# A change to a kernel

A Trainium2 kernel in raw Bass. Each change is traced through the code before it is run; then its result is given, and at the end why.

## The inputs

From the reference program:

~~~python
kernel_name = 'mk_macaron_d1_jaxref_r8_8325b7'
~~~

The reference program's inputs, by name, type and shape:

~~~text
L0_attn_x: float32 [32, 256, 128]
L0_attn_A_log: float32 [128, 16]
L0_attn_B_param: float32 [128, 16]
L0_attn_C_param: float32 [128, 16]
L0_attn_log_dt: float32 [128]
L0_attn_in_w: float32 [256, 128]
L0_attn_in_b: float32 [256]
L0_attn_out_w: float32 [128, 128]
L0_attn_out_b: float32 [128]
L0_attn_ln_g: float32 [128]
L0_attn_ln_b: float32 [128]
L0_ffn_gamma_x: float32 [128]
L0_ffn_gamma_slot: float32 [128]
L0_ffn_slot_embeds: float32 [8, 64, 128]
L0_ffn_w1: float32 [128, 512]
L0_ffn_w2: float32 [512, 128]
~~~

## The kernel

This version passes the check below. Parts that the changes do not touch are left out, as marked.

~~~python
import math
from contextlib import ExitStack
import concourse.bass as bass
from concourse import mybir
F32 = mybir.dt.float32
F32R = mybir.dt.float32r
F16 = mybir.dt.float16
BF16 = mybir.dt.bfloat16
ALU = mybir.AluOpType
ACT = mybir.ActivationFunctionType
AX = mybir.AxisListType.X
P = 128
LN_EPS = 1e-5
RMS_EPS = 1e-12
LOG_A_MIN = math.log(1e-8)
DT_MIN, DT_MAX = 1e-4, 1.0
CLIP = 10.0
HALF = 4096.0
WIDE = 32768.0
def macaron_kernel(nc, x_in, A_log, B_param, C_param, log_dt, in_w, in_b, out_w, out_b,
                   ln_g, ln_b, gamma_x, gamma_slot, slot_embeds, w1, w2, out):
    NB, SEQ, D = x_in.shape
    TT = SEQ // P
    NT = NB * TT
    NS = A_log.shape[1]
    SLOTS = slot_embeds.shape[0] * slot_embeds.shape[1]
    ST = SLOTS // P
    HID = w1.shape[1]
    HT = HID // P
    assert D == P and TT == 2 and ST == 4 and HT == 4 and NB % 2 == 0
    CH = 8
    NCH = D // CH
    RING = 6
    LAG0 = SEQ // 2 - 1
    KP = 384
    XCH = 8
    XB = NB // XCH
    x_dram = x_in.rearrange("b (h p) d -> p (b h) d", p=P)
    out_dram = out.rearrange("b (h p) d -> p (b h) d", p=P)
    resp_dram = nc.dram_tensor("resp_dram", [D, 2, KP], F16, kind="Internal")
    ctx = ExitStack()
    with ctx:
        def sb(name, shape, dt=F32, where=ctx):
            return where.enter_context(nc.sbuf_tensor(name, shape, dt))
        def psum(name, shape):
            return ctx.enter_context(nc.psum_tensor(name, shape, F32))
        def sem(name):
            return ctx.enter_context(nc.semaphore(name))
        x = sb("x", [P, NT, D])
        ident = sb("ident", [P, P])
# ... lines 51 to 80 left out
        upd = sb("upd", [P, TT, D])
        sig = sb("sig", [P, TT, D])
        rsig = sb("rsig", [P, TT, D])
        xn = sb("xn", [P, 2, TT, D + 1], F32)
        xTh = sb("xTh", [P, 2, SEQ], F32R)
        xTl = sb("xTl", [P, 2, SEQ], F32R)
        E_c = sb("E_c", [P, TT, SLOTS], F32)
        E_d = sb("E_d", [P, TT, SLOTS], F32)
        E_cTh = sb("E_cTh", [P, 2, ST, SEQ], F16)
        E_cTl = sb("E_cTl", [P, 2, ST, SEQ], F16)
        slots_n = sb("slots_n", [P, ST, D], F32)
        sTh = sb("sTh", [P, SLOTS], F32R)
        sTl = sb("sTl", [P, SLOTS], F32R)
        hT = sb("hT", [P, HT, SLOTS], F32)
        proch = sb("proch", [P, ST, D], F16)
        procl = sb("procl", [P, ST, D], F16)
        cscale = sb("cscale", [P, 1])
        colmax = sb("colmax", [P, ST], F32)
        ncolmax = sb("ncolmax", [P, ST], BF16)
        rowmax = sb("rowmax", [P, TT], F32)
        nrowmax = sb("nrowmax", [P, TT], F32)
        rowsum = sb("rowsum", [P, 2, TT], F32)
        rrow = sb("rrow", [P, TT], F32)
        hrrow = sb("hrrow", [P, 2, TT], F32)
        rslot = sb("rslot", [P, 2, 2], F32)
        setup = ExitStack()
        raw_w1 = sb("raw_w1", [P, HID], F32, setup)
        raw_se = sb("raw_se", [P, ST, D], F32, setup)
        raw_in = sb("raw_in", [P, 2, D], F32, setup)
# ... lines 110 to 156 left out
        oscale = sb("oscale", [P, 1], F32, setup)
        brep = sb("brep", [P, 2 * D], F32, setup)
        setup.close()
        toep = sb("toep", [P, RING, CH, 2, SEQ], F16)
        res, resb, yg, updc = xc, xm, mT[:, SEQ:].rearrange("p (h d) -> p h d", h=TT), sig
        bankL = psum("bankL", [P, TT, SLOTS])
        bankT = psum("bankT", [P, 2, 512])
        bankH = psum("bankH", [P, 2, 512])
        bankM = psum("bankM", [P, 2, 512])
        LT = bankT[:, :, :].rearrange("p a (s t) -> p (a s) t", t=SEQ)
        SC = 130
        slot_ps = bankH[:, :, 0:2 * SC].rearrange("p a (s c) -> p a s c", c=SC)
        w_se, w_g, w_w1, w_w2, w_ssm, w_io = (sem(n) for n in ("w_se", "w_g", "w_w1", "w_w2", "w_ssm", "w_io"))
        x_in_s = [sem(f"x_in{c}") for c in range(XCH)]
        consts = sem("consts")
        dve_seq = sem("dve_seq")
        pool_seq = sem("pool_seq")
        se_sum, se_floor, se_scale, se_row = (sem(n) for n in ("se_sum", "se_floor", "se_scale", "se_row"))
        seT_ps, se_s, w1h_s, w1_s = (sem(n) for n in ("seT_ps", "se_s", "w1h_s", "w1_s"))
        wsum_s, bound_ps, b2_s, rb_s, w2_s = (sem(n) for n in ("wsum_s", "bound_ps", "b2_s", "rb_s", "w2_s"))
        bias_s, ones_s, rstd_s, EcTh_s, proch_s = (sem(n) for n in ("bias_s", "ones_s", "rstd_s", "EcTh_s", "proch_s"))
        n2_s, nrm_s, in_row, inT_ps, mix_set = (sem(n) for n in ("n2_s", "nrm_s", "in_row", "inT_ps", "mix_set"))
        ssm_exp, logA_s, powers_s, cbs_s = (sem(n) for n in ("ssm_exp", "logA_s", "powers_s", "cbs_s"))
        resp_s = sem("resp_s")
        resp_out = sem("resp_out")
        toep_s = [sem(f"toep{c}") for c in range(RING)]
        bn_s, mv_s, var_s, scale_s = (sem(n) for n in ("bn_s", "mv_s", "var_s", "scale_s"))
        mbn_s, mag_s, mvar_s = (sem(n) for n in ("mbn_s", "mag_s", "mvar_s"))
        xn_s, xT_ps, xTh_s, xT_s = (sem(n) for n in ("xn_s", "xT_ps", "xTh_s", "xT_s"))
        LT_ps, L_ps, Ld_ps = (sem(n) for n in ("LT_ps", "L_ps", "Ld_ps"))
        cmax_s, ncmax_s, rmax_s, nrmax_s = (sem(n) for n in ("cmax_s", "ncmax_s", "rmax_s", "nrmax_s"))
        Ec_s, Ed_s, EcT_ps, EcT_s = (sem(n) for n in ("Ec_s", "Ed_s", "EcT_ps", "EcT_s"))
        rrow_s, hrrow_s = sem("rrow_s"), sem("hrrow_s")
        slots_ps, rslot_s, slots_s = (sem(n) for n in ("slots_ps", "rslot_s", "slots_s"))
        sT_ps, sTh_s, sT_s = (sem(n) for n in ("sT_ps", "sTh_s", "sT_s"))
        h_ps, gelu_s, proc_ps, proc_s = (sem(n) for n in ("h_ps", "gelu_s", "proc_ps", "proc_s"))
        out_ps, x_s = sem("out_ps"), sem("x_s")
        mscale_s, xc_s, xm_s, mT_ps, mT_s = (sem(n) for n in ("mscale_s", "xc_s", "xm_s", "mT_ps", "mT_s"))
        uz_ps, e_s, zc_s, uh_s, u_s = (sem(n) for n in ("uz_ps", "e_s", "zc_s", "uh_s", "u_s"))
# ... lines 196 to 201 left out
        def steps(eng, body, first, loop_from, loop_to, last):
            for i in range(first, loop_from):
                body(i, i % 2, lambda k, i=i: 0 <= i + k < NB)
            with eng.Fori(0, (loop_to - loop_from) // 2, 1) as j:
                for p in range(2):
                    body(j * 2 + (loop_from + p), (loop_from + p) % 2, lambda k: True)
            for i in range(loop_to, last + 1):
                body(i, i % 2, lambda k, i=i: 0 <= i + k < NB)
        def h_bank(k):
            return (bankH[:, 0, :], bankH[:, 1, :], bankM[:, 0, :], bankH[:, 0, :])[k]
        def i_is(i, n):
            return type(i) is int and i == n
        def tile(t, n=1):
            return x[:, bass.ds(t, n), :]
        FFN1 = dict(first=-3, loop_from=3, loop_to=NB - 3, last=NB + 2)
        FFN2 = dict(first=-4, loop_from=2, loop_to=NB - 4, last=NB - 1)
        CONV_ROUNDS = NCH // RING
        def split3(eng, out_ap, ah, al, bh, bl, stop=True, start=True):
            eng.matmul(out_ap, ah, bh, start=start, stop=False)
            eng.matmul(out_ap, ah, bl, start=False, stop=False)
            return eng.matmul(out_ap, al, bh, start=False, stop=stop)
        def toeplitz(s, c, part, lag):
            return toep[:, s, c, part, lag:lag + P]
        def u_part(part, b):
            v = u[:, :, part, :].rearrange("p c (h b) -> p h c b", h=2)
            return v[:, :, :, bass.ds(b, 1)].rearrange("p h c o -> p h (c o)")
        u32 = u[:, :, :, :].rearrange("p c s n -> p (c s n)").bitcast(F32).rearrange("p (c n) -> p c n", n=2 * NB)
        def y_of(c, n):
            return u32[:, bass.ds(c, n), :]
        def conv_bank(s):
            b = (bankH, bankM, bankL)[s // 2]
            return b[:, s % 2, :].rearrange("p (c n) -> p c n", n=2 * NB)
        def conv_rounds(eng, chunk):
            with eng.Fori(0, CONV_ROUNDS, 1) as j:
                for s in range(RING):
                    chunk(j * RING + s, s, j)
            for s in range(NCH - CONV_ROUNDS * RING):
                chunk(CONV_ROUNDS * RING + s, s, CONV_ROUNDS)
        @block.sync
        def _(sp):
            sp.dma_start(raw_se[:, :, :], slot_embeds.rearrange("e t d -> (e t) d")
                         .rearrange("(s p) d -> p s d", p=P)).then_inc(w_se, 16)
            for c in range(XCH):
# ... lines 245 to 252 left out
                if c == 1:
                    sp.dma_start(raw_in[:, :, :], in_w.rearrange("(r p) d -> p r d", p=P)).then_inc(w_io, 16)
                    for r in range(2):
                        sp.dma_start(inb[:, r:r + 1], in_b[r * P:(r + 1) * P].rearrange("(p o) -> p o", o=1))\
                          .then_inc(w_io, 16)
                    sp.dma_start(grow[:, :], ln_g.partition_broadcast(P)).then_inc(w_io, 16)
                    sp.dma_start(brow[:, :], ln_b.partition_broadcast(P)).then_inc(w_io, 16)
                    sp.dma_start(raw_out[:, :], out_w).then_inc(w_io, 16)
                    sp.dma_start(obias[:, :], out_b.partition_broadcast(P)).then_inc(w_io, 16)
            sp.wait_ge(resp_s, 4)
            sp.dma_start(resp_dram[:, :, :], respp[:, :, :]).then_inc(resp_out, 16)
            sp.wait_ge(resp_out, 16)
            sp.wait_ge(mix_set, 1)
            for c in range(NCH):
                s = c % RING
                if c >= RING:
                    sp.wait_ge(conv_ps, c - RING + 1)
                for part in range(2):
                    src = bass.AP(resp_dram, c * CH * 2 * KP + part * KP,
                                  [[1, P], [2 * KP, CH], [1, SEQ]])
                    sp.dma_start(toep[:, s, :, part, :], src).then_inc(toep_s[s], 16)
            with sp.Fori(0, NB // 2, 1) as j:
                sp.wait_ge(x_s, j * 2 + (NB + 2))
                sp.dma_start(out_dram[:, bass.ds(j * 4, 4), :], x[:, bass.ds(j * 4, 4), :]).then_inc(stored, 16)
            sp.wait_ge(stored, 16 * (NB // 2))
        @block.gpsimd
        def _(pool):
            pool.memset(ident[:, :], 0.0).then_inc(consts, 1)
            pool.memset(identb[:, :], 0.0).then_inc(consts, 1)
            pool.memset(flip[:, :], 0.0).then_inc(consts, 1)
            pool.wait_ge(consts, 3)
            for m in (ident, identb):
                pool.affine_select(out=m[:, :], in_=m[:, :], compare_op=ALU.not_equal, fill=1.0, base=0,
                                   pattern=[[-1, P]], channel_multiplier=1).then_inc(consts, 1)
            pool.affine_select(out=flip[:, :], in_=flip[:, :], compare_op=ALU.not_equal, fill=1.0, base=1 - P,
                               pattern=[[1, P]], channel_multiplier=1).then_inc(consts, 1)
            pool.iota(lags[:, :], pattern=[[1, SEQ]], base=0, channel_multiplier=0,
                      allow_small_or_imprecise_dtypes=True).then_inc(consts, 1)
            pool.memset(mhalf[:, :], -0.5).then_inc(consts, 1)
            pool.memset(half[:, :], 0.5).then_inc(consts, 1)
            pool.memset(mone[:, :], -1.0).then_inc(consts, 1)
            pool.wait_ge(consts, 10)
            count = [0]
            def link(ins):
                count[0] += 1
                ins.then_inc(pool_seq, 1)
                pool.wait_ge(pool_seq, count[0])
# ... lines 300 to 303 left out
            link(pool.tensor_scalar(logA[:, :], expA[:, :], dt[:, 0:1], -1.0, ALU.mult, ALU.mult))
            pool.tensor_scalar(logA[:, :], logA[:, :], LOG_A_MIN, 0.0, ALU.max, ALU.min).then_inc(logA_s, 1)
            def gains():
                link(pool.tensor_tensor(cb[:, :], Bp[:, :], Cp[:, :], ALU.mult))
# ... lines 308 to 318 left out
            def response(q):
                n = NS // 2
                pool.wait_ge(powers_s, (q + 1) * n)
                mine = powers[:, q * n:(q + 1) * n, :]
                link(pool.tensor_tensor(mine, mine, cb[:, q * n:(q + 1) * n].unsqueeze(2).to_broadcast([P, n, SEQ]),
                                        ALU.mult))
                while n > 1:
                    n //= 2
                    link(pool.tensor_tensor(mine[:, 0:n, :], mine[:, 0:n, :], mine[:, n:2 * n, :], ALU.add))
                if q == 1:
                    link(pool.tensor_tensor(resp[:, :], powers[:, 0, :], powers[:, NS // 2, :], ALU.add))
            def response_parts():
                pool.memset(respp[:, :, 0:LAG0], 0.0).then_inc(resp_s, 1)
                pool.memset(respp[:, :, LAG0 + SEQ:KP], 0.0).then_inc(resp_s, 1)
                pool.tensor_copy(respp[:, 0, LAG0:LAG0 + SEQ], resp[:, :]).then_inc(resp_s, 1)
                pool.wait_ge(resp_s, 3)
                pool.tensor_tensor(respp[:, 1, LAG0:LAG0 + SEQ], resp[:, :], respp[:, 0, LAG0:LAG0 + SEQ],
                                   ALU.subtract).then_inc(resp_s, 1)
            def centred(dst, b, done, value):
                t = b * TT
                pool.tensor_tensor(dst, tile(t, TT), nmean[:, bass.ds(t, TT)].unsqueeze(2).to_broadcast([P, TT, D]),
                                   ALU.add).then_inc(done, 1)
                pool.wait_ge(done, value)
            def ffn_scale(base, i, par, has):
                if has(3):
                    pool.wait_ge(var_s, i + (base + 4))
                    pool.tensor_tensor(scale_x[:, 1 - par, :], floor_var[:, 1 - par, :], mhalf[:, 0:TT], ALU.pow)\
                        .then_inc(scale_s, 1)
            def body1(i, par, has):
                if has(-2):
                    pool.wait_ge(mscale_s, i - 1)
                    if has(-3):
                        pool.wait_ge(mT_ps, i - 2)
                    centred(xc[:, :, :], i - 2, xc_s, i - 1)
                    pool.tensor_tensor(xm[:, :, :], xc[:, :, :], mix_scale[:, par, :].unsqueeze(2).to_broadcast([P, TT, D]),
                                       ALU.mult).then_inc(xm_s, 1)
                ffn_scale(0, i, par, has)
                if has(-1):
                    pool.wait_ge(mvar_s, 2 * i)
                    pool.tensor_tensor(mix_scale[:, 1 - par, :], mix_var[:, 0, 1 - par, :], mhalf[:, 0:TT],
                                       ALU.pow).then_inc(mscale_s, 1)
                    pool.tensor_tensor(rstd[:, bass.ds((i - 1) * TT, TT)], mix_var[:, 1, 1 - par, :], mhalf[:, 0:TT],
                                       ALU.pow).then_inc(rstd_s, 1)
                if i_is(i, -2):
                    gains()
                if i_is(i, -1):
                    pool.wait_ge(b2_s, 1)
                    pool.tensor_tensor(rb[:, :], b2[:, :], mhalf[:, 0:1], ALU.pow).then_inc(rb_s, 1)
                if i_is(i, 0):
                    pool.wait_ge(n2_s, 1)
                    pool.tensor_tensor(nrm[:, :], n2[:, :], mhalf[:, 0:1], ALU.pow).then_inc(nrm_s, 1)
                for q in range(2):
                    if i_is(i, q):
                        response(q)
                if i_is(i, 2):
                    response_parts()
            def residual(i, has):
                c = i + 4
                if has(3):
                    pool.wait_ge(upd_s, c)
                centred(res[:, :, :], c, rc_s, i + 5)
                pool.tensor_tensor(res2[:, :, :], res[:, :, :],
                                   rstd[:, bass.ds(c * TT, TT)].unsqueeze(2).to_broadcast([P, TT, D]),
                                   ALU.mult).then_inc(res_s, 1)
                pool.wait_ge(res_s, i + 5)
                pool.tensor_tensor(resb[:, :, :], res2[:, :, :], obias[:, :].unsqueeze(1).to_broadcast([P, TT, D]),
                                   ALU.add).then_inc(resb_s, 1)
            def body2(i, par, has):
                if i_is(i, -4):
# ... lines 388 to 397 left out
                    if not i_is(i, -4):
                        residual(i, has)
                ffn_scale(NB, i, par, has)
            steps(pool, body1, **FFN1)
            pool.wait_ge(mT_ps, NB)
            pool.wait_ge(rstd_s, NB)
            steps(pool, body2, **FFN2)
        @block.scalar
        def _(act):
# ... lines 407 to 426 left out
            def second_half(base, i):
                act.wait_ge(sT_ps, i + (base + 1))
                act.activation(sTh[:, :], bankM[:, 0, :], ACT.Copy).then_inc(sTh_s, 1)
                for k in range(HT):
                    act.wait_ge(h_ps, i * HT + (base * HT + k + 1))
                    act.activation(hT[:, k, :], h_bank(k), ACT.Gelu).then_inc(gelu_s, 1)
            def combine_weights(base, i, nxt):
                act.wait_ge(nrmax_s, i + (base + 2))
                for t in range(TT):
                    act.activation(E_c[:, t, :], bankL[:, t, :], ACT.Exp, bias=nrowmax[:, t:t + 1],
                                   accum_out=rowsum[:, nxt, t:t + 1]).then_inc(Ec_s, 1)
            def parts(base, i, nxt, has):
                if has(0):
                    act.wait_ge(proc_ps, i + (base + 1))
                    act.activation(proch[:, :, :].rearrange("p s d -> p (s d)"), bankH[:, 1, :], ACT.Copy)\
                       .then_inc(proch_s, 1)
                if has(1):
                    act.wait_ge(Ld_ps, i + (base + 2))
                    act.activation(E_d[:, :, :], bankL[:, :, :], ACT.Exp).then_inc(Ed_s, 1)
                    act.wait_ge(EcT_ps, i + (base + 2))
                    act.activation(E_cTh[:, nxt, :, :], LT, ACT.Copy, scale=HALF).then_inc(EcTh_s, 1)
            def body1(i, par, has):
                if has(0):
                    second_half(0, i)
                if has(1):
                    combine_weights(0, i, 1 - par)
                if has(-2):
                    act.wait_ge(mT_ps, i - 1)
                    act.activation(mT[:, :], bankH[:, 0, :], ACT.Copy).then_inc(mT_s, 1)
                parts(0, i, 1 - par, has)
                if has(-2):
                    uz = bankM[:, 0, :].rearrange("p (h r c) -> p h r c", h=2, r=2)
                    act.wait_ge(uz_ps, i - 1)
                    act.activation(u_part(0, i - 2), uz[:, :, 0, :], ACT.Copy).then_inc(uh_s, 1)
                    if has(-3):
                        act.wait_ge(e1_s, i - 2)
                    act.activation(sig[:, :, :], uz[:, :, 1, :], ACT.Exp, scale=-1.0).then_inc(e_s, 1)
                    act.activation(z[:, :, bass.ds(i - 2, 1), :].rearrange("p h o c -> p h (o c)"), uz[:, :, 1, :],
                                   ACT.Copy).then_inc(zc_s, 1)
            def body2(i, par, has):
                if has(0):
                    second_half(NB, i)
                if has(1):
                    combine_weights(NB, i, 1 - par)
                if has(4):
                    act.wait_ge(ygT_ps, i + 5)
                    act.activation(mT[:, 0:SEQ], bankH[:, 0, 0:SEQ], ACT.Copy).then_inc(ygT_s, 1)
                parts(NB, i, 1 - par, has)
            steps(act, body1, **FFN1)
            act.sem_inc(y_s, RING)
            def take_y(c, s, j):
                act.wait_ge(conv_ps, c + 1)
                act.activation(y_of(c * CH, CH), conv_bank(s), ACT.Copy).then_inc(y_s, 1)
# ... lines 480 to 482 left out
        def _(dve):
            count = [0]
            def link(ins):
                count[0] += 1
                ins.then_inc(dve_seq, 1)
                dve.wait_ge(dve_seq, count[0])
            for h in range(2):
                e = dve.memset(xn[:, h, :, D:D + 1], 1.0)
            dve.memset(ones[:, :], 1.0).then_inc(ones_s, 1)
            link(dve.memset(brep[:, 0:P], 0.0))
            link(dve.memset(brep[0:1, 0:P], 1.0))
# ... lines 494 to 498 left out
            dve.tensor_tensor(se_n[:, :, :], raw_se[:, :, :],
                              gslot[:, :].unsqueeze(1).to_broadcast([P, ST, D]), ALU.mult).then_inc(se_row, 1)
            dve.wait_ge(se_sum, 1)
            dve.tensor_scalar(ms[:, :], ss[:, :], 1.0 / D, RMS_EPS * RMS_EPS / D, ALU.mult, ALU.max).then_inc(se_floor, 1)
            def slots_scale():
                dve.wait_ge(se_row, 1)
                dve.wait_ge(se_scale, 1)
                for s in range(ST):
                    e = dve.tensor_scalar(se_n[:, s, :], se_n[:, s, :], sef[:, s:s + 1], None, ALU.mult)
                e.then_inc(se_row, 1)
            def slots_parts():
                dve.wait_ge(seT_ps, 1)
                link(dve.tensor_copy(seh[:, :], bankH[:, 0, :]))
                dve.tensor_tensor(sel[:, :], bankH[:, 0, :], seh[:, :].bitcast(F32), ALU.subtract).then_inc(se_s, 1)
            def w1_parts():
                dve.wait_ge(w_w1, 32)
                dve.wait_ge(w1h_s, 1)
                link(dve.tensor_scalar(w1g[:, :], raw_w1[:, :], gxcol[:, 0:1], None, ALU.mult))
                dve.tensor_tensor(w1l[:, :], w1g[:, :], w1h[:, :].bitcast(F32), ALU.subtract).then_inc(w1_s, 1)
            def in_rows():
                dve.wait_ge(w_io, 112)
                link(dve.tensor_tensor(inw[:, :, :], raw_in[:, :, :],
                                       brow[:, :].unsqueeze(1).to_broadcast([P, 2, D]), ALU.mult))
                link(dve.reduce_sum(bias[:, :], inw[:, :, :], AX))
                link(dve.tensor_tensor(bias[:, :], bias[:, :], inb[:, :], ALU.add))
                link(dve.tensor_tensor(inw[:, :, :], raw_in[:, :, :],
                                       grow[:, :].unsqueeze(1).to_broadcast([P, 2, D]), ALU.mult))
                link(dve.tensor_tensor(insq[:, 0, :], inw[:, 0, :], inw[:, 0, :], ALU.mult))
                link(dve.reduce_sum(n2[:, :], insq[:, 0, :], AX))
                dve.tensor_scalar(n2[:, :], n2[:, :], float(D) * 1.01, 1e-30, ALU.mult, ALU.max).then_inc(n2_s, 1)
# ... lines 529 to 541 left out
            def in_parts():
                dve.wait_ge(inT_ps, 1)
                link(dve.tensor_copy(brep[:, :], bankH[:, 0, 0:2 * D]))
                dve.tensor_copy(inT[:, :], bankM[:, 0, 0:2 * D])
                dve.tensor_scalar(outT[:, :], bankM[:, 0, 2 * D:3 * D], oscale[:, 0:1], None, ALU.mult)\
                   .then_inc(bias_s, 1)
            def bias_parts():
                link(dve.tensor_copy(binh[:, :], brep[:, :]))
                link(dve.tensor_tensor(brep[:, :], brep[:, :], binh[:, :].bitcast(F32), ALU.subtract))
                dve.tensor_copy(binh[64:P, :], brep[64:P, :]).then_inc(mix_set, 1)
            def proc_bound():
                dve.wait_ge(bound_ps, 1)
                link(dve.reduce_max(w2max[:, :], bankH[:, 1, 0:D], AX))
                link(dve.tensor_tensor(b2[:, :], w2max[:, :], bankH[:, 1, D:D + 1], ALU.mult))
                dve.tensor_scalar(b2[:, :], b2[:, :], D * 1.01 / (WIDE * WIDE), 1e-30, ALU.mult, ALU.max)\
                   .then_inc(b2_s, 1)
            def w2_scale():
                dve.wait_ge(rb_s, 1)
                dve.wait_ge(w_w2, 16)
                dve.tensor_scalar(w2s[:, :, :], raw_w2[:, :, :], rb[:, 0:1], None, ALU.mult).then_inc(w2_s, 1)
                link(dve.reciprocal(bscale[:, :], rb[:, :]))
                link(dve.tensor_scalar(cscale[:, :], bscale[:, :], 0.5 / HALF, None, ALU.mult))
            def silu_z(i):
                z_b = z[:, :, bass.ds(i - 3, 1), :].rearrange("p h o c -> p h (o c)")
                dve.wait_ge(e1_s, i - 2)
                dve.reciprocal(rsig[:, :, :], upd[:, :, :]).then_inc(sig_s, 1)
                dve.wait_ge(sig_s, i - 2)
                dve.wait_ge(zc_s, i - 2)
                dve.tensor_tensor(z_b, z_b, rsig[:, :, :], ALU.mult).then_inc(z_s, 1)
            def ffn_body(base, i, par, has):
                first = base == 0
                nxt = 1 - par
                if has(1):
# ... lines 575 to 578 left out
                    dve.wait_ge(L_ps, i + (base + 2))
                    dve.reduce_max(rowmax[:, :], bankL[:, :, :], AX).then_inc(rmax_s, 1)
                    dve.wait_ge(LT_ps, i + (base + 2))
                    dve.reduce_max(colmax[:, :], LT, AX).then_inc(cmax_s, 1)
                    dve.wait_ge(rmax_s, i + (base + 2))
                    dve.tensor_scalar(nrowmax[:, :], rowmax[:, :], -1.0, None, ALU.mult).then_inc(nrmax_s, 1)
                    dve.wait_ge(cmax_s, i + (base + 2))
                    dve.tensor_scalar(ncolmax[:, :], colmax[:, :], -1.0, None, ALU.mult).then_inc(ncmax_s, 1)
                elif first and has(-1):
                    dve.wait_ge(x_s, i)
                elif not first and has(3):
# ... lines 590 to 592 left out
                if has(2):
                    dve.wait_ge(xT_ps, i + (base + 3))
                    dve.tensor_copy(xTh[:, par, :], bankM[:, 1, 0:SEQ]).then_inc(xTh_s, 1)
                    dve.wait_ge(xTh_s, i + (base + 3))
                    dve.tensor_tensor(xTl[:, par, :], bankM[:, 1, 0:SEQ], xTh[:, par, :].bitcast(F32),
# ... lines 598 to 645 left out
                if has(3):
                    dve.wait_ge(mv_s, i + (base + 4))
                    dve.tensor_scalar(floor_var[:, nxt, :], mean_var[:, nxt, :, 1],
                                      LN_EPS * RMS_EPS * RMS_EPS / D, None, ALU.max).then_inc(var_s, 1)
                if again:
                    dve.wait_ge(mag_s, i)
                    dve.tensor_scalar(mix_var[:, 0, nxt, :], new_mv[:, :, 1], 1.0 + LN_EPS, LN_EPS * LN_EPS,
                                      ALU.mult, ALU.add)
                    dve.tensor_scalar(mix_var[:, 1, nxt, :], new_mv[:, :, 1], LN_EPS, None, ALU.add).then_inc(mvar_s, 1)
                    dve.tensor_scalar(nmean[:, bass.ds((i - 1) * TT, TT)], new_mv[:, :, 0], -1.0, None, ALU.mult)\
                       .then_inc(mvar_s, 1)
                if first and i_is(i, 1):
                    in_parts()
                if first and has(-2):
                    uz = bankM[:, 0, :].rearrange("p (h r c) -> p h r c", h=2, r=2)
                    dve.wait_ge(uh_s, i - 1)
                    dve.wait_ge(zc_s, i - 1)
                    dve.tensor_tensor(u_part(1, i - 2), uz[:, :, 0, :], u_part(0, i - 2), ALU.subtract).then_inc(u_s, 1)
                side = not first and has(4)
                if side:
                    dve.wait_ge(resb_s, i + 5)
                    dve.wait_ge(o_ps, i + 5)
                    dve.tensor_tensor(upd[:, :, :], bankM[:, 0, 0:SEQ].rearrange("p (h d) -> p h d", h=2),
                                      resb[:, :, :], ALU.add).then_inc(upd_s, 1)
                if first and i_is(i, -1):
                    w2_scale()
                if has(1):
                    dve.wait_ge(Ec_s, i * TT + (base + 2) * TT)
                    dve.reciprocal(rrow[:, :], rowsum[:, nxt, :]).then_inc(rrow_s, 1)
                if side:
                    dve.wait_ge(upd_s, i + 5)
                    dve.tensor_scalar(updc[:, :, :], upd[:, :, :], CLIP, -CLIP, ALU.min, ALU.max).then_inc(updc_s, 1)
                if has(1):
                    dve.wait_ge(rrow_s, i + (base + 2))
                    dve.tensor_scalar(hrrow[:, nxt, :], rrow[:, :], cscale[:, 0:1], None, ALU.mult).then_inc(hrrow_s, 1)
                    dve.wait_ge(slots_ps, i + (base + 2))
                    dve.reciprocal(rslot[:, :, :], slot_ps[:, :, :, D]).then_inc(rslot_s, 1)
                if side:
                    dve.wait_ge(updc_s, i + 5)
                    dve.tensor_tensor(tile((i + 4) * TT, TT), tile((i + 4) * TT, TT), updc[:, :, :], ALU.add)\
                       .then_inc(mixed, 1)
                if has(1):
                    dve.wait_ge(rslot_s, i + (base + 2))
                    dve.tensor_tensor(slots_n[:, :, :].rearrange("p (a s) d -> p a s d", a=2), slot_ps[:, :, :, 0:D],
                                      rslot[:, :, :].unsqueeze(3).to_broadcast([P, 2, 2, D]), ALU.mult)\
                       .then_inc(slots_s, 1)
                if has(1):
                    dve.wait_ge(EcTh_s, i + (base + 2))
                    dve.scalar_tensor_tensor(out=E_cTl[:, nxt, :, :], in0=LT, scalar=HALF, in1=E_cTh[:, nxt, :, :],
                                             op0=ALU.mult, op1=ALU.subtract).then_inc(EcT_s, 1)
                if has(1):
                    dve.wait_ge(sTh_s, i + (base + 2))
                    dve.tensor_tensor(sTl[:, :], bankM[:, 0, :], sTh[:, :].bitcast(F32), ALU.subtract).then_inc(sT_s, 1)
                if has(3):
                    dve.wait_ge(scale_s, i + (base + 4))
# ... lines 701 to 719 left out
        def _(pe):
            def combine(par, t):
                dst = bankM[:, 1, t * D:(t + 1) * D]
                for s in range(ST):
                    eh, el = (m[:, par, s, t * P:(t + 1) * P] for m in (E_cTh, E_cTl))
                    pe.matmul(dst, eh, proch[:, s, :], start=(s == 0), stop=False)
                    pe.matmul(dst, eh, procl[:, s, :], start=False, stop=False)
                    e = pe.matmul(dst, el, proch[:, s, :], start=False, stop=(s == ST - 1))
                return e
            def set_up_slots():
                pe.wait_ge(se_row, 2)
                for s in range(ST):
                    e = pe.transpose(bankH[:, 0, s * P:(s + 1) * P], se_n[:, s, :], ident[:, :])
                e.then_inc(seT_ps, 1)
                pe.wait_ge(ones_s, 1)
                pe.wait_ge(wsum_s, 2)
                for k in range(HT):
                    pe.matmul(bankH[:, 1, 0:D], ones[:, :], w2sq[:, k, :], start=(k == 0), stop=(k == HT - 1))
                pe.matmul(bankH[:, 1, D:D + 1], ones[:, :], w1sum[:, :], start=True, stop=True).then_inc(bound_ps, 1)
            def set_up_mixer():
                pe.wait_ge(in_row, 1)
                pe.wait_ge(w_io, 112)
                for r in range(2):
                    pe.transpose(bankM[:, 0, r * D:(r + 1) * D], inw[:, r, :], ident[:, :])
                    pe.matmul(bankH[:, 0, r * D:(r + 1) * D], bias[:, r:r + 1].to_broadcast([P, P]), ident[:, :],
                              start=True, stop=True)
                pe.transpose(bankM[:, 0, 2 * D:3 * D], raw_out[:, :], ident[:, :]).then_inc(inT_ps, 1)
            def ffn_body(base, i, par, has):
                first = base == 0
                nxt = 1 - par
                side = has(-2) if first else has(4)
                n_side = i - 1 if first else i + 5
                if has(0):
                    pe.wait_ge(slots_s, i + (base + 1))
                    if first and has(-3):
                        pe.wait_ge(u_s, i - 2)
                    if not first:
                        pe.wait_ge(upd_s, min(i + 4, NB) if type(i) is int else i + 4)
                    for s in range(ST):
                        e = pe.transpose(bankM[:, 0, s * P:(s + 1) * P], slots_n[:, s, :], ident[:, :])
                    e.then_inc(sT_ps, 1)
                if has(1):
                    pe.wait_ge(xT_s, i + (base + 2))
# ... lines 763 to 774 left out
                if has(0):
# ... lines 776 to 779 left out
                    for k in range(HT):
                        if k == 3:
                            pe.wait_ge(gelu_s, i * HT + (base * HT + 1))
                        split3(pe, h_bank(k), w1h[:, k * P:(k + 1) * P], w1l[:, k * P:(k + 1) * P],
                               sTh[:, :], sTl[:, :]).then_inc(h_ps, 1)
                if has(2):
                    pe.wait_ge(xn_s, i + (base + 3))
                    if has(-1):
                        pe.wait_ge(x_s, i + base)
                    if has(1):
                        pe.wait_ge(xT_s, i + (base + 2))
                    for t in range(TT):
                        e = pe.transpose(bankM[:, 1, t * P:(t + 1) * P], xn[:, par, t, 0:D], ident[:, :])
                    e.then_inc(xT_ps, 1)
                if first and i_is(i, -2):
                    set_up_slots()
                if has(0):
                    for k in range(2):
                        pe.wait_ge(gelu_s, i * HT + (base * HT + 2 + k))
                        project(k)
                if side:
                    if has(0):
                        pe.wait_ge(gelu_s, i * HT + (base * HT + HT))
                    if first:
                        pe.wait_ge(xm_s, n_side)
# ... lines 805 to 851 left out
                        e = pe.matmul(bankM[:, 0, t * D:(t + 1) * D], mT[:, t * P:(t + 1) * P], outT[:, :],
                                      start=True, stop=True)
                    e.then_inc(o_ps, 1)
                if has(1):
                    pe.wait_ge(Ed_s, i + (base + 2))
                    if has(0):
                        pe.wait_ge(proc_s, i + (base + 1))
                    if first and i_is(i, -1):
                        pe.wait_ge(b2_s, 1)
                    if first and i_is(i, 1):
                        pe.wait_ge(bias_s, 1)
                    if side:
                        pe.wait_ge(mT_s if first else ygT_s, n_side)
                    for s in range(ST):
                        for t in range(TT):
                            e = pe.matmul(slot_ps[:, s // 2, s % 2, 0:D + 1], E_d[:, t, s * P:(s + 1) * P],
                                          xn[:, nxt, t, :], start=(t == 0), stop=(t == TT - 1))
                    e.then_inc(slots_ps, 1)
                if has(0):
                    pe.wait_ge(proc_s, i + (base + 1))
                    if has(2):
                        pe.wait_ge(xT_s, i + (base + 3))
                    combine(par, 0)
                    combine(par, 1).then_inc(out_ps, 1)
            def project(k):
                for s in range(ST):
                    e = pe.matmul(bankH[:, 1, s * D:(s + 1) * D], hT[:, k, s * P:(s + 1) * P], w2s[:, k, :],
                                  start=(k == 0 and s == 0), stop=(k == HT - 1), skip_group_check=True)
                return e
            pe.wait_ge(consts, 10)
            steps(pe, lambda i, par, has: ffn_body(0, i, par, has), **FFN1)
            pe.wait_ge(u_s, NB)
            pe.wait_ge(x_s, NB)
            def convolve(g, s, j):
# ... lines 886 to 903 left out
_INS = ['L0_attn_x', 'L0_attn_A_log', 'L0_attn_B_param', 'L0_attn_C_param', 'L0_attn_log_dt', 'L0_attn_in_w',
        'L0_attn_in_b', 'L0_attn_out_w', 'L0_attn_out_b', 'L0_attn_ln_g', 'L0_attn_ln_b', 'L0_ffn_gamma_x',
        'L0_ffn_gamma_slot', 'L0_ffn_slot_embeds', 'L0_ffn_w1', 'L0_ffn_w2']
def kernel(**inputs):
# ... lines 908 to 913 left out
    for name in _INS:
        a = _np.ascontiguousarray(inputs[name])
        arrays[f"in_{name}"] = a
        args.append(nc.dram_tensor(f"in_{name}", a.shape, _mybir.dt.from_np(a.dtype), kind="ExternalInput").ap())
    args.append(nc.dram_tensor("out_x", inputs['L0_attn_x'].shape, _mybir.dt.from_np(_np.dtype("float32")),
# ... lines 919 to 922 left out
~~~

## The check

Each version is built for the chip and then run in the instruction-level simulator with its race detector on. The run must end, and the outputs must be finite and agree with the reference within bounds. A version can fail by a data race, a semaphore race, a deadlock, NaN or inf, wrong values, a read of memory that it has not written, or a refusal by the build. The simulator fills memory that was never written with NaN and refuses most reads of bytes that still belong to an earlier tile.

## Change 1, to the kernel above

~~~diff
--- before.py
+++ after.py
@@ -17,6 +17,8 @@
 CLIP = 10.0
 HALF = 4096.0
 WIDE = 32768.0
+SHIFT = math.log(HALF)
+ROUND = 2.0 ** -8
 def macaron_kernel(nc, x_in, A_log, B_param, C_param, log_dt, in_w, in_b, out_w, out_b,
                    ln_g, ln_b, gamma_x, gamma_slot, slot_embeds, w1, w2, out):
     NB, SEQ, D = x_in.shape
@@ -30,7 +32,8 @@
     assert D == P and TT == 2 and ST == 4 and HT == 4 and NB % 2 == 0
     CH = 8
     NCH = D // CH
-    RING = 6
+    RING = 8
+    EARLY = 5
     LAG0 = SEQ // 2 - 1
     KP = 384
     XCH = 8
@@ -81,28 +84,36 @@
         upd = sb("upd", [P, TT, D])
         sig = sb("sig", [P, TT, D])
         rsig = sb("rsig", [P, TT, D])
-        xn = sb("xn", [P, 2, TT, D + 1], F32)
+        xn = sb("xn", [P, 2, TT, D], F32)
+        xnh = sb("xnh", [P, 2, TT, D + 1], F16)
+        xnl = sb("xnl", [P, 2, TT, D], F16)
         xTh = sb("xTh", [P, 2, SEQ], F32R)
         xTl = sb("xTl", [P, 2, SEQ], F32R)
         E_c = sb("E_c", [P, TT, SLOTS], F32)
-        E_d = sb("E_d", [P, TT, SLOTS], F32)
-        E_cTh = sb("E_cTh", [P, 2, ST, SEQ], F16)
-        E_cTl = sb("E_cTl", [P, 2, ST, SEQ], F16)
         slots_n = sb("slots_n", [P, ST, D], F32)
         sTh = sb("sTh", [P, SLOTS], F32R)
         sTl = sb("sTl", [P, SLOTS], F32R)
-        hT = sb("hT", [P, HT, SLOTS], F32)
         proch = sb("proch", [P, ST, D], F16)
         procl = sb("procl", [P, ST, D], F16)
         cscale = sb("cscale", [P, 1])
         colmax = sb("colmax", [P, ST], F32)
         ncolmax = sb("ncolmax", [P, ST], BF16)
+        ncm = sb("ncm", [P, 2, ST], F32)
         rowmax = sb("rowmax", [P, TT], F32)
         nrowmax = sb("nrowmax", [P, TT], F32)
         rowsum = sb("rowsum", [P, 2, TT], F32)
         rrow = sb("rrow", [P, TT], F32)
         hrrow = sb("hrrow", [P, 2, TT], F32)
         rslot = sb("rslot", [P, 2, 2], F32)
+        ffn = ExitStack()
+        E_d = sb("E_d", [P, TT, SLOTS], F32, ffn)
+        E_dh = sb("E_dh", [P, TT, SLOTS], F16, ffn)
+        E_dl = sb("E_dl", [P, TT, SLOTS], F16, ffn)
+        E_cTh = sb("E_cTh", [P, 2, ST, SEQ], F16, ffn)
+        E_cTl = sb("E_cTl", [P, 2, ST, SEQ], F16, ffn)
+        hT = sb("hT", [P, HT, SLOTS], F32, ffn)
+        ffn.close()
+        toep_late = sb("toep_late", [P, RING - EARLY, CH, 2, SEQ], F16)
         setup = ExitStack()
         raw_w1 = sb("raw_w1", [P, HID], F32, setup)
         raw_se = sb("raw_se", [P, ST, D], F32, setup)
@@ -157,7 +168,7 @@
         oscale = sb("oscale", [P, 1], F32, setup)
         brep = sb("brep", [P, 2 * D], F32, setup)
         setup.close()
-        toep = sb("toep", [P, RING, CH, 2, SEQ], F16)
+        toep_early = sb("toep_early", [P, EARLY, CH, 2, SEQ], F16)
         res, resb, yg, updc = xc, xm, mT[:, SEQ:].rearrange("p (h d) -> p h d", h=TT), sig
         bankL = psum("bankL", [P, TT, SLOTS])
         bankT = psum("bankT", [P, 2, 512])
@@ -174,6 +185,8 @@
         se_sum, se_floor, se_scale, se_row = (sem(n) for n in ("se_sum", "se_floor", "se_scale", "se_row"))
         seT_ps, se_s, w1h_s, w1_s = (sem(n) for n in ("seT_ps", "se_s", "w1h_s", "w1_s"))
         wsum_s, bound_ps, b2_s, rb_s, w2_s = (sem(n) for n in ("wsum_s", "bound_ps", "b2_s", "rb_s", "w2_s"))
+        Edh_s, Edl_s, xnp_s, ncm_s = (sem(n) for n in ("Edh_s", "Edl_s", "xnp_s", "ncm_s"))
+        xnh_s = sem("xnh_s")
         bias_s, ones_s, rstd_s, EcTh_s, proch_s = (sem(n) for n in ("bias_s", "ones_s", "rstd_s", "EcTh_s", "proch_s"))
         n2_s, nrm_s, in_row, inT_ps, mix_set = (sem(n) for n in ("n2_s", "nrm_s", "in_row", "inT_ps", "mix_set"))
         ssm_exp, logA_s, powers_s, cbs_s = (sem(n) for n in ("ssm_exp", "logA_s", "powers_s", "cbs_s"))
@@ -220,8 +233,10 @@
             eng.matmul(out_ap, ah, bh, start=start, stop=False)
             eng.matmul(out_ap, ah, bl, start=False, stop=False)
             return eng.matmul(out_ap, al, bh, start=False, stop=stop)
+        def toep_slot(s):
+            return toep_early[:, s, :, :, :] if s < EARLY else toep_late[:, s - EARLY, :, :, :]
         def toeplitz(s, c, part, lag):
-            return toep[:, s, c, part, lag:lag + P]
+            return toep_slot(s)[:, c, part, lag:lag + P]
         def u_part(part, b):
             v = u[:, :, part, :].rearrange("p c (h b) -> p h c b", h=2)
             return v[:, :, :, bass.ds(b, 1)].rearrange("p h c o -> p h (c o)")
@@ -229,7 +244,7 @@
         def y_of(c, n):
             return u32[:, bass.ds(c, n), :]
         def conv_bank(s):
-            b = (bankH, bankM, bankL)[s // 2]
+            b = (bankH, bankM, bankL, bankT)[s // 2]
             return b[:, s % 2, :].rearrange("p (c n) -> p c n", n=2 * NB)
         def conv_rounds(eng, chunk):
             with eng.Fori(0, CONV_ROUNDS, 1) as j:
@@ -265,12 +280,14 @@
             sp.wait_ge(mix_set, 1)
             for c in range(NCH):
                 s = c % RING
+                if c == EARLY:
+                    sp.wait_ge(out_ps, NB)
                 if c >= RING:
                     sp.wait_ge(conv_ps, c - RING + 1)
                 for part in range(2):
                     src = bass.AP(resp_dram, c * CH * 2 * KP + part * KP,
                                   [[1, P], [2 * KP, CH], [1, SEQ]])
-                    sp.dma_start(toep[:, s, :, part, :], src).then_inc(toep_s[s], 16)
+                    sp.dma_start(toep_slot(s)[:, :, part, :], src).then_inc(toep_s[s], 16)
             with sp.Fori(0, NB // 2, 1) as j:
                 sp.wait_ge(x_s, j * 2 + (NB + 2))
                 sp.dma_start(out_dram[:, bass.ds(j * 4, 4), :], x[:, bass.ds(j * 4, 4), :]).then_inc(stored, 16)
@@ -344,6 +361,16 @@
                     pool.wait_ge(var_s, i + (base + 4))
                     pool.tensor_tensor(scale_x[:, 1 - par, :], floor_var[:, 1 - par, :], mhalf[:, 0:TT], ALU.pow)\
                         .then_inc(scale_s, 1)
+            def xn_parts(base, i, par, has):
+                if has(3):
+                    nxt = 1 - par
+                    pool.wait_ge(xn_s, i + (base + 4))
+                    if has(1):
+                        pool.wait_ge(slots_ps, i + (base + 2))
+                    pool.tensor_copy(xnh[:, nxt, :, 0:D], xn[:, nxt, :, :]).then_inc(xnh_s, 1)
+                    pool.wait_ge(xnh_s, i + (base + 4))
+                    pool.tensor_tensor(xnl[:, nxt, :, :], xn[:, nxt, :, :], xnh[:, nxt, :, 0:D], ALU.subtract)\
+                        .then_inc(xnp_s, 1)
             def body1(i, par, has):
                 if has(-2):
                     pool.wait_ge(mscale_s, i - 1)
@@ -372,6 +399,7 @@
                         response(q)
                 if i_is(i, 2):
                     response_parts()
+                xn_parts(0, i, par, has)
             def residual(i, has):
                 c = i + 4
                 if has(3):
@@ -398,6 +426,7 @@
                     if not i_is(i, -4):
                         residual(i, has)
                 ffn_scale(NB, i, par, has)
+                xn_parts(NB, i, par, has)
             steps(pool, body1, **FFN1)
             pool.wait_ge(mT_ps, NB)
             pool.wait_ge(rstd_s, NB)
@@ -442,7 +471,9 @@
                        .then_inc(proch_s, 1)
                 if has(1):
                     act.wait_ge(Ld_ps, i + (base + 2))
-                    act.activation(E_d[:, :, :], bankL[:, :, :], ACT.Exp).then_inc(Ed_s, 1)
+                    act.activation(E_dh[:, :, :], bankL[:, :, :], ACT.Exp).then_inc(Edh_s, 1)
+                    for t in range(TT):
+                        act.activation(E_d[:, t, :], bankL[:, t, :], ACT.Exp).then_inc(Ed_s, 1)
                     act.wait_ge(EcT_ps, i + (base + 2))
                     act.activation(E_cTh[:, nxt, :, :], LT, ACT.Copy, scale=HALF).then_inc(EcTh_s, 1)
             def body1(i, par, has):
@@ -487,7 +518,7 @@
                 ins.then_inc(dve_seq, 1)
                 dve.wait_ge(dve_seq, count[0])
             for h in range(2):
-                e = dve.memset(xn[:, h, :, D:D + 1], 1.0)
+                e = dve.memset(xnh[:, h, :, D:D + 1], 1.0)
             dve.memset(ones[:, :], 1.0).then_inc(ones_s, 1)
             link(dve.memset(brep[:, 0:P], 0.0))
             link(dve.memset(brep[0:1, 0:P], 1.0))
@@ -583,7 +614,11 @@
                     dve.wait_ge(rmax_s, i + (base + 2))
                     dve.tensor_scalar(nrowmax[:, :], rowmax[:, :], -1.0, None, ALU.mult).then_inc(nrmax_s, 1)
                     dve.wait_ge(cmax_s, i + (base + 2))
-                    dve.tensor_scalar(ncolmax[:, :], colmax[:, :], -1.0, None, ALU.mult).then_inc(ncmax_s, 1)
+                    for k, slack in enumerate((ROUND, -ROUND)):
+                        e = dve.tensor_scalar(ncm[:, k, :], colmax[:, :], -1.0 - slack, SHIFT, ALU.mult, ALU.add)
+                    e.then_inc(ncm_s, 1)
+                    dve.wait_ge(ncm_s, i + (base + 2))
+                    dve.tensor_tensor(ncolmax[:, :], ncm[:, 0, :], ncm[:, 1, :], ALU.min).then_inc(ncmax_s, 1)
                 elif first and has(-1):
                     dve.wait_ge(x_s, i)
                 elif not first and has(3):
@@ -656,17 +691,21 @@
                        .then_inc(mvar_s, 1)
                 if first and i_is(i, 1):
                     in_parts()
-                if first and has(-2):
-                    uz = bankM[:, 0, :].rearrange("p (h r c) -> p h r c", h=2, r=2)
-                    dve.wait_ge(uh_s, i - 1)
-                    dve.wait_ge(zc_s, i - 1)
-                    dve.tensor_tensor(u_part(1, i - 2), uz[:, :, 0, :], u_part(0, i - 2), ALU.subtract).then_inc(u_s, 1)
                 side = not first and has(4)
                 if side:
                     dve.wait_ge(resb_s, i + 5)
                     dve.wait_ge(o_ps, i + 5)
                     dve.tensor_tensor(upd[:, :, :], bankM[:, 0, 0:SEQ].rearrange("p (h d) -> p h d", h=2),
                                       resb[:, :, :], ALU.add).then_inc(upd_s, 1)
+                if has(1):
+                    for t in range(TT):
+                        dve.wait_ge(Ed_s, i * TT + ((base + 1) * TT + 1 + t))
+                        dve.tensor_tensor(E_dl[:, t, :], E_d[:, t, :], E_dh[:, t, :], ALU.subtract).then_inc(Edl_s, 1)
+                if first and has(-2):
+                    uz = bankM[:, 0, :].rearrange("p (h r c) -> p h r c", h=2, r=2)
+                    dve.wait_ge(uh_s, i - 1)
+                    dve.wait_ge(zc_s, i - 1)
+                    dve.tensor_tensor(u_part(1, i - 2), uz[:, :, 0, :], u_part(0, i - 2), ALU.subtract).then_inc(u_s, 1)
                 if first and i_is(i, -1):
                     w2_scale()
                 if has(1):
@@ -686,9 +725,10 @@
                        .then_inc(mixed, 1)
                 if has(1):
                     dve.wait_ge(rslot_s, i + (base + 2))
-                    dve.tensor_tensor(slots_n[:, :, :].rearrange("p (a s) d -> p a s d", a=2), slot_ps[:, :, :, 0:D],
-                                      rslot[:, :, :].unsqueeze(3).to_broadcast([P, 2, 2, D]), ALU.mult)\
-                       .then_inc(slots_s, 1)
+                    for a in range(2):
+                        dve.tensor_tensor(slots_n[:, 2 * a:2 * a + 2, :], slot_ps[:, a, :, 0:D],
+                                          rslot[:, a, :].unsqueeze(2).to_broadcast([P, 2, D]), ALU.mult)\
+                           .then_inc(slots_s, 1)
                 if has(1):
                     dve.wait_ge(EcTh_s, i + (base + 2))
                     dve.scalar_tensor_tensor(out=E_cTl[:, nxt, :, :], in0=LT, scalar=HALF, in1=E_cTh[:, nxt, :, :],
@@ -750,12 +790,13 @@
                 side = has(-2) if first else has(4)
                 n_side = i - 1 if first else i + 5
                 if has(0):
-                    pe.wait_ge(slots_s, i + (base + 1))
                     if first and has(-3):
                         pe.wait_ge(u_s, i - 2)
                     if not first:
                         pe.wait_ge(upd_s, min(i + 4, NB) if type(i) is int else i + 4)
                     for s in range(ST):
+                        if s % 2 == 0:
+                            pe.wait_ge(slots_s, i * 2 + (base * 2 + 1 + s // 2))
                         e = pe.transpose(bankM[:, 0, s * P:(s + 1) * P], slots_n[:, s, :], ident[:, :])
                     e.then_inc(sT_ps, 1)
                 if has(1):
@@ -789,7 +830,7 @@
                     if has(1):
                         pe.wait_ge(xT_s, i + (base + 2))
                     for t in range(TT):
-                        e = pe.transpose(bankM[:, 1, t * P:(t + 1) * P], xn[:, par, t, 0:D], ident[:, :])
+                        e = pe.transpose(bankM[:, 1, t * P:(t + 1) * P], xn[:, par, t, :], ident[:, :])
                     e.then_inc(xT_ps, 1)
                 if first and i_is(i, -2):
                     set_up_slots()
@@ -852,8 +893,18 @@
                         e = pe.matmul(bankM[:, 0, t * D:(t + 1) * D], mT[:, t * P:(t + 1) * P], outT[:, :],
                                       start=True, stop=True)
                     e.then_inc(o_ps, 1)
-                if has(1):
-                    pe.wait_ge(Ed_s, i + (base + 2))
+                def slots_passes(parts, first_pass, last_pass):
+                    for s in range(ST):
+                        dst = slot_ps[:, s // 2, s % 2, :]
+                        for n, (ed, xp, cols) in enumerate(parts):
+                            for t in range(TT):
+                                e = pe.matmul(dst[:, 0:cols], ed[:, t, s * P:(s + 1) * P], xp[:, nxt, t, :],
+                                              start=(first_pass and n == 0 and t == 0),
+                                              stop=(last_pass and t == TT - 1), skip_group_check=True)
+                    return e
+                if has(1):
+                    pe.wait_ge(Edh_s, i + (base + 2))
+                    pe.wait_ge(xnp_s, i + (base + 2))
                     if has(0):
                         pe.wait_ge(proc_s, i + (base + 1))
                     if first and i_is(i, -1):
@@ -862,16 +913,16 @@
                         pe.wait_ge(bias_s, 1)
                     if side:
                         pe.wait_ge(mT_s if first else ygT_s, n_side)
-                    for s in range(ST):
-                        for t in range(TT):
-                            e = pe.matmul(slot_ps[:, s // 2, s % 2, 0:D + 1], E_d[:, t, s * P:(s + 1) * P],
-                                          xn[:, nxt, t, :], start=(t == 0), stop=(t == TT - 1))
-                    e.then_inc(slots_ps, 1)
+                    slots_passes(((E_dh, xnh, D + 1), (E_dh, xnl, D)), True, False)
                 if has(0):
                     pe.wait_ge(proc_s, i + (base + 1))
                     if has(2):
                         pe.wait_ge(xT_s, i + (base + 3))
                     combine(par, 0)
+                if has(1):
+                    pe.wait_ge(Edl_s, i * TT + ((base + 2) * TT))
+                    slots_passes(((E_dl, xnh, D + 1),), False, True).then_inc(slots_ps, 1)
+                if has(0):
                     combine(par, 1).then_inc(out_ps, 1)
             def project(k):
                 for s in range(ST):
~~~

### Trace

1. The diff, in order.
 - Constants: SHIFT = log 4096, ROUND = 2^-8, RING 6 to 8, EARLY = 5.
 - Buffers: xn loses its ones column. xnh (F16, D+1 columns), xnl, E_dh, E_dl and ncm are new. E_d, E_dh, E_dl, E_cTh, E_cTl and hT go into a closed stack `ffn`, whose bytes toep_late reuses. toep_early overlays setup.
 - Semaphores: Edh_s, Edl_s, xnp_s, ncm_s, xnh_s.
 - toep_slot picks early or late; conv_bank gains bankT.
 - sync: `wait_ge(out_ps, NB)` at c == 5.
 - gpsimd: xn_parts closes each body.
 - scalar: one E_dh exp, then two E_d exps, with Ed_s now 2 per trip.
 - vector: ones go to xnh; ncolmax comes through ncm; E_dl is added; the u_part(1) block moves down; slots_n is split, with slots_s now 2 per trip.
 - tensor: slots_s waits are split; the transpose reads xn unsliced; slots_passes uses bankH in two pieces around combine(par, 0).

2. Ring. conv_bank views 512 columns as c × 2·NB with CH = 8, so NB = 32. NCH = 16, CONV_ROUNDS = 2, no remainder. Slot 7 maps to bankT[:, 1, :], a legal index. Chunk 8 waits conv_ps ≥ 1, chunk 15 waits ≥ 8. toep_late takes s = 5, 6, 7 as indices 0 to 2. convolve is partly left out.

3. Does a toep_late DMA land on E_d or hT while FFN1 reads them? Chunk 5 is issued after out_ps ≥ 32, raised by the last `combine(par, 1)` of FFN1. By the TensorE page of the Trainium skill, matmuls complete in program order, so every earlier PE read of those bytes is done, and PE had waited on the ACT and DVE writers. This overlay is ordered.

4. xnh parity. At trip i the pool fills batch i+3 at index 1-par, after `slots_ps, i + (base + 2)`, the completion of the slot passes for batch i+1, which read the same index. First trip i = -3: xn_s ≥ 1, and has(1) is false. At i = -1 PE waits xnp_s ≥ 1, produced at pool trip -3. At i = 5 it waits xnp_s ≥ 7, produced at pool trip 3. No wait refers to its own trip's product. The ones in column D come from the vector memset ahead of `ones_s`, on which PE waits in set_up_slots at i = -2, before the first pass. GpSimd touches only SBUF here.

5. E_d counts. At i = -1 the vector waits Ed_s ≥ 1, then 2; ACT gives two. At i = 5 it waits 13 and 14, and seven trips give 14. PE waits Edl_s ≥ 2 and 14. For FFN2, i = -1 and base 32 give 65 and 66 after 64, which agrees. The next E_dh write follows the next Ld_ps, which PE raises after its passes over the old values.

6. Could moving u_part(1) behind E_dl form a cycle? E_dl needs Ed_s, hence Ld_ps, which precedes the passes on PE. u_s is waited on by PE only at the next trip's top. The first half of the passes needs Edh_s, xnp_s, proc_s and mT_s (ygT_s in FFN2), with b2_s at i = -1 and bias_s at i = 1, and none of these is printed as waiting on that trip's own E_dl. Some lines of ffn_body are left out, so the trace claims no more. On the printed lines there is no cycle.

7. fp16 range of E_dh. ncm row 0 is -colmax(1 + 2^-8) + 8.318 and row 1 is -colmax(1 - 2^-8) + 8.318; the minimum takes the safe side for either sign of colmax. bf16 rounding is at most 2^-9 relative, so the exponent stays near 8.3 at most and E_dh near 4096, under 65504. The factor cancels in slots_n, which divides by column D.

8. slots_s: two increments per trip; at i = 0 PE waits 1, then 2; at i = 5, 11 and 12. slots_n[:, 0:2] is exactly what s = 0, 1 transpose. This matches.

9. PSUM flags in slots_passes. `dst = slot_ps[:, s // 2, s % 2, :]` puts s = 0 at bankH bank 0 columns 0-129 and s = 1 at the same bank, columns 130-259; s = 2 and 3 share the next bank. The start flag is `first_pass and n == 0 and t == 0`, so each of the four s values has its own start. Does a start for s = 1 harm the open group of s = 0? The PSUM page says a first_mm matmul clears the written bits of the whole 2 KiB bank over the quadrants it writes, not the data.

10. Run for the first piece, bank 0. s = 0, t = 0: start, bits of columns 0-128 set. Then t = 1, and the xnl pair, accumulate. s = 1, t = 0: start clears every bit in the bank, those of s = 0 included; columns 130-258 are then set and accumulated. Bank 1 goes likewise for s = 2 then s = 3. State: bits for s = 0 and s = 2 are clear, with their data present.

11. Second piece, `slots_passes(((E_dl, xnh, D + 1),), False, True)`, all start=False. For s = 0, t = 0 the bits are clear, so columns 0-128 are overwritten by E_dl·xnh; t = 1 accumulates on that. The E_dh sums of s = 0 are lost, and equally those of s = 2. s = 1 and s = 3 accumulate correctly. Before the change each s group finished before the next start, so a cleared bit was never needed. `project` avoids this with `start=(k == 0 and s == 0)`. skip_group_check=True keeps the group check from refusing it.

12. What the lost groups become. Column D holds the sum of rounding residuals E_d - E_dh, of either sign and often near zero. slots_n = residual sum of x over residual sum: a ratio whose tail goes as 1/|g|. Half the slots of every batch are affected, 256 × 32 per FFN, from the first batch on. An ordinary ratio is about the size of one xn row, finite but wrong.

13. Does it stay finite? proch is F16, and w2s is scaled by rb so that |proc| ≤ WIDE = 32768 for slots no longer than an xn row (b2 uses D · w2max · w1 sum). A slot ρ times too long scales proc almost linearly. The bound is loose: typical factors near 1/11 from w1 and about 1/10 from the w2 product leave the largest entry near 32768 · ρ · 0.007, so ρ of a few hundred passes 65504. With a 1/|g| tail that is roughly 0.05 to 0.3 percent of slots, several among 8192 per FFN. proch is then inf, the residual procl is -inf, and combine adds inf and -inf into NaN in bankM, hence in x. This rests on an estimate and on a cast that overflows to inf.

14. Weighing. The lost accumulation is certain on every schedule; orderings, counts and ranges checked above close. The forecast is failure from the clearing of bits in slots_passes. Residual denominators near zero make an fp16 overflow in proch, and so NaN, somewhat likelier than merely finite wrong outputs.

Verdict before the run: it produces NaN or inf (chance of passing: 3 in 100).

### Result

The version produced NaN or inf.

~~~text
NonfiniteError: proch has 94 nonfinite elements, 0.1434326171875%
~~~

## Trying a fix

Steps 9 to 13 found this: the starts for s = 1 and s = 3 clear the bits of s = 0 and s = 2, whose E_dh sums the E_dl passes then overwrite. The 94 nonfinite elements are 0.1434326171875% of the 65536 in proch, fitting the overflow in step 13. Only the first group in each bank may start.

~~~diff
--- before.py
+++ after.py
@@ -900,5 +900,5 @@
                             for t in range(TT):
                                 e = pe.matmul(dst[:, 0:cols], ed[:, t, s * P:(s + 1) * P], xp[:, nxt, t, :],
-                                              start=(first_pass and n == 0 and t == 0),
+                                              start=(first_pass and s % 2 == 0 and n == 0 and t == 0),
                                               stop=(last_pass and t == TT - 1), skip_group_check=True)
                     return e
~~~

The starts for s = 0 and s = 2 clear their banks. The first matmuls for s = 1 and s = 3 then overwrite disjoint columns under clear bits, and every E_dl pass accumulates. Between the pieces combine(par, 0) touches only bankM. The idiom is that of project. No count or byte changes. The risk left is a second fault in convolve or other left-out lines, such as use of bankT or the eight slots, which the early failure hid; a pass is likelier. Chance of passing: 86 in 100.

The patched version passed the check.

The run confirms that one start per bank clears the fault, with no second fault behind it in this check; the patched version was not run on a chip. It does not show how the 94 elements arose. The patch cures the fault and gives up nothing: the two pieces around `combine(par, 0)`, the fp16 split and the eight slots all stay.

## Why change 1 failed

The PSUM page of the Trainium skill gives the deciding rule: a start clears the written bits, not the data, of the whole 2 KiB bank in the quadrants written, and a later matmul without a start overwrites where the bit is clear.

The old loop was safe because it finished each group, with all its sums, before the next start in that bank. A chip would be harmed too: the same page says wrong numbers come with no error.

The trace in hindsight. Steps 10 and 11 decided it, by following the bits across both pieces.

Step 4 is false in "No wait refers to its own trip's product": `pool.wait_ge(xnh_s, i + (base + 4))` waits on that trip's own copy, and `slots_ps, i + (base + 2)` on PE's count of the same trip. It is harmless, since of `xn_parts` PE needs only `xnp_s` from two trips earlier, and the Pool products that PE waits for in the same trip, `xm_s` or `yg_s`, are issued ahead of `xn_parts`.

Step 6 is false in "only at the next trip's top": `pe.wait_ge(u_s, NB)` also follows FFN1.

Step 7 is false in "bf16 rounding is at most 2^-9 relative": bf16 keeps eight significant bits, so rounding to nearest can err by nearly 2^-8, which is the slack that `ROUND` allows; its bound near 8.3 still holds.

Step 13's size factors are guesses, and its `procl` and `x` sequel lies past the reported buffer. The result settles that `proch` becomes nonfinite. The order of `Ld_ps` in steps 5 and 6 and step 7's use of `ncolmax` rest on left-out lines. The pass of the patched version agrees with them but tests none alone.

To carry over. When an accumulation group is split so that other groups start in the same PSUM bank and quadrants before it resumes, list every start flag per bank and follow the written bits into the resumed matmuls, especially under `skip_group_check=True`.
